# A change to a kernel

A Trainium2 kernel in raw Bass. Each change is traced through the code before it is run; then its result is given, and at the end why.

## The inputs

The reference program's inputs, by name, type and shape:

~~~text
x: float32 [16, 512, 512]
ctx_768: float32 [16, 120, 384]
g_xattn: float32 [1]
g_ffn: float32 [1]
L0_xattn_Wq: float32 [512, 512]
L0_xattn_bq: float32 [512]
L0_xattn_Wk: float32 [384, 512]
L0_xattn_bk: float32 [512]
L0_xattn_Wv: float32 [384, 512]
L0_xattn_bv: float32 [512]
L0_xattn_Wo: float32 [512, 512]
L0_xattn_bo: float32 [512]
L0_ffn_weight_q: int8 [512, 512]
L0_ffn_weight_scale: float32 [512]
L0_ffn_bias: float32 [512]
~~~

## The kernel

This version passes the check below. Parts that the changes do not touch are left out, as marked.

~~~python
from contextlib import ExitStack
import numpy as np
import concourse.bass as bass
from concourse import mybir
ALU = mybir.AluOpType
ACT = mybir.ActivationFunctionType
AX = mybir.AxisListType
F32 = mybir.dt.float32
F32R = mybir.dt.float32r
BF16 = mybir.dt.bfloat16
I8 = mybir.dt.int8
I32 = mybir.dt.int32
P = 128
HEADS = 16
DH = 32
ROWG = P // DH
BANK = 512
QRING = 5
LN_EPS = 1e-5
Q_EPS = 1e-6
Q_MAX = 127.0
MAGIC = 1.5 * 2.0 ** 23
def nth(n, per, k=0):
    return n * per + k + 1
def gated_layer(nc, x, x_t, ctx_t, consts_f32, consts_bf16, consts_pick, g_xattn, g_ffn, wq, bq, wk, bk, wv, bv, wo, bo,
                wq8, w_scale, w_bias, out):
    B, S, D = x.shape
    PAIRS, _, CT, KEYS2 = ctx_t.shape
    KEYS = KEYS2 // 2
    QT = S // P
    DT = D // P
    SCALE = float(DH) ** -0.5
    assert S == BANK and D == BANK and QT == 4 and DT == 4 and HEADS == DT * ROWG and B == 2 * PAIRS and B >= 4
    x_v = x.rearrange("b (t p) d -> b t p d", t=QT)
    out_v = out.rearrange("b (t p) d -> b t p d", t=QT)
    rstd_rows = nc.dram_tensor("rstd_rows", (2, S), F32).ap()
    rstd_v = rstd_rows.rearrange("h (t p) -> h p t", t=QT)
    with ExitStack() as ctx:
        def sb(name, shape, dt=F32):
            return ctx.enter_context(nc.sbuf_tensor(name, shape, dt))
        def ps(name, shape, dt=F32):
            return ctx.enter_context(nc.psum_tensor(name, shape, dt))
        def sem(name):
            return ctx.enter_context(nc.semaphore(name))
# ... lines 45 to 87 left out
        bank_a, bank_b = ps("bank_a", [P, BANK]), ps("bank_b", [P, BANK])
# ... lines 89 to 106 left out
        rows_ready = sem("rows_ready")
        x_stats, x_mean, x_pool = sem("x_stats"), sem("x_mean"), sem("x_pool")
        x_scaled, xt_hi_done, x_split = sem("x_scaled"), sem("xt_hi_done"), sem("x_split")
        ctx_hi_done, ctx_split = sem("ctx_hi_done"), sem("ctx_split")
        k_done, k_hi_done, k_split = sem("k_done"), sem("k_hi_done"), sem("k_split")
        q_done, q_hi_done, q_split = sem("q_done"), sem("q_hi_done"), sem("q_split")
        v_done, v_ready = sem("v_done"), sem("v_ready")
        a_done, max_done, max_split = sem("a_done"), sem("max_done"), sem("max_split")
        max_turned, max_copied = sem("max_turned"), sem("max_copied")
# ... lines 116 to 118 left out
        xb_ready = sem("xb_ready")
        proj_done, x1_ready = sem("proj_done"), sem("x1_ready")
        x1_stats, x1_mean, x1_pool = sem("x1_stats"), sem("x1_mean"), sem("x1_pool")
        cen_ready, amax_done, q_steps = sem("cen_ready"), sem("amax_done"), sem("q_steps")
# ... lines 123 to 132 left out
        REST = 5
        PAIR = 2 * DT
        STRIPS = [slice(r * DH, (r + 1) * DH) for r in range(ROWG)]
        def is_batch(n):
            return 0 <= n < B
        def keys_of(n):
            return slice((n % 2) * KEYS, (n % 2 + 1) * KEYS)
        def key_tiles(n):
            return n // 2, 2 * (n % 2), 2 * (n % 2) + 1
        def ring(n, j):
            return (n * DT + j) % QRING
        def x1_of(n):
            return x1 if n < B - 1 else xt
        def flat(tile):
            return tile[:].rearrange("p c n -> p (c n)")
        @block.sync
        def _(sp):
            def load(landed, dst, src):
                sp.dma_start(dst, src).then_inc(landed, 16)
            def rows(w):
                return w.rearrange("(c p) n -> p c n", p=P)
            def load_x(n, t):
                if n > 1 or t >= 2:
                    sp.wait_ge(x_stats, nth(n, QT, t) - 2)
                load(x_landed[t % 2], x_in[:, t % 2], x_v[n, t])
            def load_xt(n):
                if n > 0:
                    sp.wait_ge(x_split, nth(n - 1, DT, 3))
                load(xt_landed, xt[:], x_t[n])
            def store_rstd(n):
                sp.wait_ge(x_pool, nth(n, 2, 1))
                sp.dma_start(rstd_v[n % 2], ln_rstd[:], allow_slow_non_contiguous=True).then_inc(rstd_stored, 16)
            def load_rstd(n):
                sp.wait_ge(rstd_stored, 16 * (n + 1))
                if n > 0:
                    sp.wait_ge(x_scaled, nth(n - 1, DT, 3))
                load(rstd_landed, rstd_b[:], rstd_rows[n % 2].partition_broadcast(P))
            def load_residual(n, t):
                if n == B - 1:
                    sp.wait_ge(x_split, nth(n, DT, 3))
                elif n > 0:
                    sp.wait_ge(out_stored[t], 16 * n)
                else:
                    sp.wait_ge(wk_lo_done, CT)
                    sp.wait_ge(wq_mean, 1)
                load(r_landed[t] if n < B - 1 else last_landed[t], x1_of(n)[:, t], x_v[n, t])
            def load_ctx(pair):
                if pair > 0:
                    sp.wait_ge(ctx_split, pair)
                load(ctx_landed, ctx_sb[:], ctx_t[pair])
            def store(n, t):
                sp.wait_ge(out_ready, nth(n, QT, t))
                sp.dma_start(out_v[n, t], x1_of(n)[:, t]).then_inc(out_stored[t], 16)
            for t in range(QT):
                load(x0_landed[t], x0_stage[:, t], x_v[0, t])
            load(wq_landed, wq_stage[:], rows(wq))
            load_xt(0)
            load(bq_landed, bq_c[:], bq)
            load(bv_landed, bv_r[:], bv.partition_broadcast(P))
            load_x(1, 0)
            load_x(1, 1)
            store_rstd(0)
            load_rstd(0)
            load(ident_landed, ident_f[:], consts_f32)
            sp.wait_ge(x_stats, nth(0, QT, 3))
            load(wo_landed, wo_stage[:], rows(wo))
            load_x(1, 2)
            load_x(1, 3)
            sp.wait_ge(wq_lo_done, DT)
            load(wv_landed, wv_stage, rows(wv))
            store_rstd(1)
            load_xt(1)
            load_rstd(1)
            load(rest_landed, u_sb[:].bitcast(I32), rows(wq8))
            load(rest_landed, gbo_r[:], bo.partition_broadcast(P))
            load(rest_landed, gws_r[:], w_scale.partition_broadcast(P))
            load(rest_landed, gbias_r[:], w_bias.partition_broadcast(P))
            load(rest_landed, ident_b[:], consts_bf16)
            load_ctx(1)
            load_x(2, 0)
            load_x(2, 1)
            load_x(2, 2)
            load_x(2, 3)
            def step(i):
                e, m, n, f = i - 2, i - 1, i + 2, i + 3
                if is_batch(n):
                    load_xt(n)
                    store_rstd(n)
                if is_batch(e):
                    store(e, 1)
                if is_batch(n):
                    load_rstd(n)
                if is_batch(f):
                    load_x(f, 0)
                    load_x(f, 1)
                if is_batch(m):
                    load_residual(m, 1)
                if is_batch(e):
                    store(e, 2)
                if is_batch(m):
                    load_residual(m, 2)
                if is_batch(f):
                    load_x(f, 2)
                if is_batch(e):
                    store(e, 3)
                if is_batch(n) and n % 2 == 0 and n // 2 + 1 < PAIRS:
                    load_ctx(n // 2 + 1)
                if is_batch(f):
                    load_x(f, 3)
                if is_batch(m):
                    load_residual(m, 3)
                    store(m, 0)
                if i < B - 1:
                    load_residual(i, 0)
            for i in range(0, B):
                if i == B - 1:
                    for t in range(QT):
                        load_residual(i, t)
                step(i)
            for t in range(1, QT):
                store(B - 2, t)
            for t in range(QT):
                store(B - 1, t)
            for t in range(QT):
                sp.wait_ge(out_stored[t], 16 * B)
        @block.tensor
        def _(pe):
            PASSES = 3
            def three(out_ap, stat, mov, first=True, last=True):
                for p, (a, b) in enumerate(((0, 0), (0, 1), (1, 0))):
                    ins = pe.matmul(out_ap, stat[a], mov[b], start=first and p == 0, stop=last and p == PASSES - 1)
                return ins
            def project_q(n, j, bank):
                cols = slice(j * P, (j + 1) * P)
                for c in range(DT):
                    if j == 0:
                        pe.wait_ge(x_split, nth(n, DT, c))
                        if n == 0:
                            pe.wait_ge(wq_lo_done, c + 1)
                    ins = three(bank[:], (wq_hi[:, c, cols], wq_lo[:, c, cols]), (xt_hi[:, c], xt_lo[:, c]),
                                c == 0, c == DT - 1)
                ins.then_inc(q_done, 1)
            def project_k(pair, j, bank):
                pe.wait_ge(ctx_split, pair + 1)
                cols = slice(j * P, (j + 1) * P)
                for c in range(CT):
                    ins = three(bank[:, 0:KEYS2], (wk_hi[:, c, cols], wk_lo[:, c, cols]), (ctx_hi[:, c], ctx_lo[:, c]),
                                c == 0, c == CT - 1)
                ins.then_inc(k_done, 1)
            def project_v(n, bank):
                pe.wait_ge(ctx_split, n // 2 + 1)
                for c in range(CT):
                    ins = three(bank[0:KEYS, :], (ctx_hi[:, c, keys_of(n)], ctx_lo[:, c, keys_of(n)]),
                                (wv_hi[:, c], wv_lo[:, c]), c == 0, c == CT - 1)
                ins.then_inc(v_done, 1)
            def scores_by_query(n, j):
                pe.wait_ge(q_split, nth(n, DT, j))
                pe.wait_ge(k_split, nth(n // 2, DT, j))
                q = (q_hi, q_lo)
                k = (k_hi[n // 2 % 2], k_lo[n // 2 % 2])
                for t in range(QT):
                    for p, (a, b) in enumerate(((0, 0), (1, 0), (0, 1))):
                        for r in range(ROWG):
                            ins = pe.matmul(scores[:, r, t * KEYS:(t + 1) * KEYS],
                                            q[a][STRIPS[r], ring(n, j), t * P:(t + 1) * P],
                                            k[b][STRIPS[r], j, keys_of(n)], start=p == 0, stop=p == PASSES - 1)
                ins.then_inc(a_done, 1)
            def turn_max(n, bank):
                pe.wait_ge(max_split, nth(n, 2, 1))
                for t in range(QT):
                    ins = pe.transpose(bank[:, t * P:(t + 1) * P],
                                       neg_max[:, t * ROWG:(t + 1) * ROWG].rearrange("p r c -> p (r c)").bitcast(F32),
                                       ident_f[:])
                ins.then_inc(max_turned, 1)
            def scores_by_key(i, j):
                q = (q_hi, q_lo)
                k = (k_hi[i // 2 % 2], k_lo[i // 2 % 2])
                for p, (a, b) in enumerate(((0, 0), (0, 1), (1, 0))):
                    for r in range(ROWG):
                        pe.matmul(scores[0:KEYS, r], k[a][STRIPS[r], j, keys_of(i)], q[b][STRIPS[r], ring(i, j)],
                                  start=p == 0, stop=False)
                for r in range(ROWG):
                    rows = slice(r * DH, r * DH + PAIR)
                    ins = pe.matmul(scores[0:KEYS, r], pick[rows, j:j + 1].broadcast_to([PAIR, KEYS]), neg_max_t[rows],
                                    start=False, stop=True)
                ins.then_inc(s_done, 1)
            def attend(i, j):
                pe.wait_ge(p_ready, nth(i, DT, j))
                if i > 0 or j > 0:
                    pe.wait_ge(o_norm, nth(i, DT, j) - 1)
                for r in range(ROWG):
                    h = slice((j * ROWG + r) * DH, (j * ROWG + r + 1) * DH)
                    pe.matmul(pv_ps[STRIPS[r], :], v_sb[i % 3][0:KEYS, h], probs[0:KEYS, r], start=True, stop=True)
                for r in range(ROWG):
                    ins = pe.matmul(sum_ps[STRIPS[r], :], ones_f[0:KEYS, :], probs[0:KEYS, r], start=True, stop=True)
                ins.then_inc(pv_done, 1)
            def project_o(m, t, bank):
                toks = slice(t * P, (t + 1) * P)
                for c in range(DT):
                    ins = three(bank[:], (o_hi[:, c, toks], o_lo[:, c, toks]), (wo_hi[:, c], wo_lo[:, c]),
                                c == 0, c == DT - 1)
                ins.then_inc(proj_done, 1)
            def turn_z(m, h, bank):
                turned = bank[:].bitcast(BF16)
                for t in (2 * h, 2 * h + 1):
                    pe.wait_ge(z_ready, nth(m, QT, t))
                    for c in range(DT):
                        at = (t % 2) * D + c * P
                        ins = pe.transpose(turned[:, at:at + P], z_b[t % 2][:, c * P:(c + 1) * P], ident_b[:])
                ins.then_inc(z_turned, 1)
            def quantised_layer(m, t, bank):
                pe.wait_ge(zt_ready, nth(m, 2, t // 2))
                for c in range(DT):
                    ins = pe.matmul(bank[:], zt[:, t % 2, c], w8_b[:, c], start=c == 0, stop=c == DT - 1)
                ins.then_inc(ffn_done, 1)
            def step(i):
                e, m, b, n = i - 2, i - 1, i + 1, i + 2
                pair, k0, k1 = key_tiles(n)
                pe.wait_ge(max_copied, nth(i, 1))
                scores_by_key(i, 0)
                if is_batch(m):
                    pe.wait_ge(o_split, nth(m, DT, 3))
                    if is_batch(b):
                        pe.wait_ge(q_split, nth(b, DT, 0))
                    else:
                        pe.wait_ge(x1_ready, nth(e, QT, 3))
                    project_o(m, 0, bank_a)
                pe.wait_ge(v_ready, nth(i, 1))
                if is_batch(e):
                    pe.wait_ge(u_ready, nth(e, QT, 1))
                attend(i, 0)
                if is_batch(e):
                    turn_z(e, 1, bank_b)
                if is_batch(b):
                    scores_by_query(b, 0)
                    if is_batch(e):
                        pe.wait_ge(zt_ready, nth(e, 2, 1))
                    project_q(b, 1, bank_b)
                if is_batch(e):
                    pe.wait_ge(x1_ready, nth(m, QT, 0))
                    quantised_layer(e, 2, bank_a)
                if is_batch(b):
                    pe.wait_ge(max_done, nth(b, DT, 0))
                scores_by_key(i, 1)
                if is_batch(e):
                    if is_batch(b):
                        pe.wait_ge(q_split, nth(b, DT, 1))
                    quantised_layer(e, 3, bank_b)
                if is_batch(m):
                    if is_batch(e):
                        pe.wait_ge(u_ready, nth(e, QT, 2))
                    else:
                        pe.wait_ge(x1_ready, nth(m, QT, 0))
                    project_o(m, 1, bank_a)
                attend(i, 1)
                if is_batch(n):
                    if is_batch(e):
                        pe.wait_ge(u_ready, nth(e, QT, 3))
                    else:
                        pe.wait_ge(q_split, nth(b, DT, 1))
                    project_k(pair, k0, bank_b)
                if is_batch(b):
                    scores_by_query(b, 1)
                if is_batch(n):
                    if is_batch(m):
                        pe.wait_ge(x1_ready, nth(m, QT, 1))
                    else:
                        pe.wait_ge(q_split, nth(b, DT, 0))
                    project_k(pair, k1, bank_a)
                if is_batch(b):
                    if is_batch(n):
                        pe.wait_ge(k_split, nth(pair, DT, k0))
                    else:
                        pe.wait_ge(u_ready, nth(e, QT, 3))
                    project_q(b, 2, bank_b)
                if is_batch(b):
                    pe.wait_ge(max_done, nth(b, DT, 1))
                else:
                    pe.wait_ge(p_ready, nth(i, DT, 1))
                scores_by_key(i, 2)
                if is_batch(m):
                    if is_batch(n):
                        pe.wait_ge(k_split, nth(pair, DT, k1))
                    else:
                        pe.wait_ge(x1_ready, nth(m, QT, 1))
                    project_o(m, 2, bank_a)
                attend(i, 2)
                if is_batch(m):
                    if is_batch(b):
                        pe.wait_ge(q_split, nth(b, DT, 2))
                    else:
                        pe.wait_ge(u_ready, nth(e, QT, 3))
                    turn_z(m, 0, bank_b)
                if is_batch(b):
                    scores_by_query(b, 2)
                    if is_batch(m):
                        pe.wait_ge(zt_ready, nth(m, 2, 0))
                    else:
                        pe.wait_ge(q_split, nth(b, DT, 2))
                    project_q(b, 3, bank_b)
                if is_batch(m):
                    pe.wait_ge(x1_ready, nth(m, QT, 2))
                    quantised_layer(m, 0, bank_a)
                if is_batch(b):
                    pe.wait_ge(max_done, nth(b, DT, 2))
                else:
                    pe.wait_ge(p_ready, nth(i, DT, 2))
                scores_by_key(i, 3)
                if is_batch(m):
                    pe.wait_ge(u_ready, nth(m, QT, 0))
                    project_o(m, 3, bank_a)
                attend(i, 3)
                if is_batch(b):
                    scores_by_query(b, 3)
                if is_batch(n):
                    pe.wait_ge(q_split, nth(b, DT, 3))
                    project_v(n, bank_b)
                    if is_batch(m):
                        pe.wait_ge(x1_ready, nth(m, QT, 3))
                    else:
                        pe.wait_ge(k_split, nth(pair, DT, k1))
                    project_q(n, 0, bank_a)
                if is_batch(b):
                    if is_batch(n):
                        pe.wait_ge(v_ready, nth(n, 1))
                    else:
                        pe.wait_ge(q_split, nth(b, DT, 3))
                    turn_max(b, bank_b)
                if is_batch(m):
                    pe.wait_ge(o_norm, nth(i, DT, 3))
                    quantised_layer(m, 1, pv_ps)
            pe.wait_ge(consts_ready, 4)
            pe.wait_ge(wq_landed, 16)
            for c in range(DT):
                ins = pe.matmul(pv_ps[:], mean_of, wq_stage[:, c], start=c == 0, stop=c == DT - 1)
            ins.then_inc(wq_mean, 1)
            pe.wait_ge(wk_lo_done, CT)
            for j in range(DT):
                project_k(0, j, scores[:, j])
            project_q(0, 0, bank_a)
            project_q(0, 1, bank_b)
            scores_by_query(0, 0)
            project_q(0, 2, sum_ps)
            pe.wait_ge(max_done, nth(0, DT, 0))
            scores_by_query(0, 1)
            pe.wait_ge(wq_centred, DT)
            project_q(0, 3, pv_ps)
            pe.wait_ge(max_done, nth(0, DT, 1))
            scores_by_query(0, 2)
            pe.wait_ge(wv_lo_done, CT)
            project_v(0, bank_a)
            pe.wait_ge(q_split, nth(0, DT, 1))
            project_v(1, bank_b)
            pe.wait_ge(max_done, nth(0, DT, 2))
            scores_by_query(0, 3)
            pe.wait_ge(v_ready, nth(0, 1))
            project_q(1, 0, bank_a)
            pe.wait_ge(v_ready, nth(1, 1))
            pe.wait_ge(ident_landed, 16)
            turn_max(0, bank_b)
            pe.wait_ge(pick_ready, 1)
            step(0)
# ... lines 495 to 505 left out
            project_o(m, 2, scores[:, 2])
            pe.wait_ge(x1_ready, nth(e, QT, 3))
            quantised_layer(e, 2, bank_a)
            project_o(m, 3, scores[:, 3])
# ... lines 510 to 521 left out
        def _(act):
            def load(landed, dst, src):
                act.dma_start(dst, src).then_inc(landed, 16)
            def high_x(n, c):
                act.wait_ge(x_scaled, nth(n, DT, c))
                if n > 0:
                    act.wait_ge(q_done, nth(n - 1, DT, 3))
                act.activation(xt_hi[:, c], xt[:, c], ACT.Copy).then_inc(xt_hi_done, 1)
            def high_ctx(pair):
                act.wait_ge(ctx_landed, 16 * (pair + 1))
                if pair > 0:
                    act.wait_ge(v_done, nth(2 * pair - 1, 1))
                act.activation(flat(ctx_hi), flat(ctx_sb), ACT.Copy).then_inc(ctx_hi_done, 1)
            def high_k(pair, j, bank):
                act.wait_ge(k_done, nth(pair, DT, j))
                act.activation(k_hi[pair % 2][:, j], bank[:, 0:KEYS2], ACT.Identity,
                               bias=bk_c[:, j:j + 1]).then_inc(k_hi_done, 1)
            def high_q(n, j, bank):
                act.wait_ge(q_done, nth(n, DT, j))
                act.activation(q_hi[:, ring(n, j)], bank[:], ACT.Identity, bias=bq_c[:, j:j + 1]).then_inc(q_hi_done, 1)
            def copy_max(n, bank):
                act.wait_ge(max_turned, nth(n, 1))
                act.activation(neg_max_t[:], bank[:], ACT.Copy).then_inc(max_copied, 1)
            def exponentials(i, j):
                act.wait_ge(s_done, nth(i, DT, j))
                if i > 0 or j > 0:
                    act.wait_ge(pv_done, nth(i, DT, j) - 1)
                act.activation(probs[0:KEYS], scores[0:KEYS], ACT.Exp, scale=SCALE).then_inc(p_ready, 1)
            def log_sums(i, j):
                act.wait_ge(pv_done, nth(i, DT, j))
                if i > 0 or j > 0:
                    act.wait_ge(o_norm, nth(i, DT, j) - 1)
                act.activation(inv_sum[:], sum_ps[:], ACT.Ln).then_inc(log_done, 1)
            def invert_sums(i, j):
                act.wait_ge(log_done, nth(i, DT, j))
                act.activation(inv_sum[:], inv_sum[:], ACT.Exp, scale=-1.0).then_inc(inv_ready, 1)
            def high_o(i, j):
                act.wait_ge(o_norm, nth(i, DT, j))
                if i > 0:
                    act.wait_ge(proj_done, nth(i - 1, QT, 3))
                act.activation(o_hi[:, j], on[:, j], ACT.Copy).then_inc(o_hi_done, 1)
            def centre(m, t):
                act.wait_ge(x1_mean, nth(m, QT, t))
                if m > 0 or t >= 2:
                    act.wait_ge(z_ready, nth(m, QT, t) - 2)
                act.activation(cen[t % 2][:], x1_of(m)[:, t], ACT.Identity, scale=-1.0,
                               bias=x1_mv[:, t, 0:1]).then_inc(cen_ready, 1)
            def integers(m, t):
                act.wait_ge(scaled, nth(m, QT, t))
                if m > 0 or t >= 2:
                    act.wait_ge(z_turned, nth(m, 2, t // 2) - 1)
                act.activation(z_b[t % 2][:], cen[t % 2][:], ACT.Copy, bias=-MAGIC).then_inc(z_ready, 1)
            def copy_zt(m, h, bank):
                act.wait_ge(z_turned, nth(m, 2, h))
                if m > 0 or h > 0:
                    act.wait_ge(ffn_done, nth(m, QT, 2 * h) - 1)
                act.activation(zt[:].rearrange("p t c s -> p (t c s)"), bank[:].bitcast(BF16), ACT.Copy).then_inc(zt_ready, 1)
            def step(i):
                e, m, b, n = i - 2, i - 1, i + 1, i + 2
                pair, k0, k1 = key_tiles(n)
                exponentials(i, 0)
                if is_batch(n) and n % 2 == 0:
                    high_ctx(n // 2)
                if is_batch(m):
                    centre(m, 0)
                log_sums(i, 0)
                if is_batch(e):
                    copy_zt(e, 1, bank_b)
                invert_sums(i, 0)
                if is_batch(b):
                    high_q(b, 1, bank_b)
                exponentials(i, 1)
                if is_batch(m):
                    centre(m, 1)
                log_sums(i, 1)
                invert_sums(i, 1)
                if is_batch(n):
                    high_k(pair, k0, bank_b)
                    high_k(pair, k1, bank_a)
                if is_batch(m):
                    integers(m, 0)
                    integers(m, 1)
                if is_batch(b):
                    high_q(b, 2, bank_b)
                exponentials(i, 2)
                if is_batch(m):
                    centre(m, 2)
                log_sums(i, 2)
                if is_batch(m):
                    copy_zt(m, 0, bank_b)
                invert_sums(i, 2)
                if is_batch(b):
                    high_q(b, 3, bank_b)
                if is_batch(n):
                    for c in range(DT):
                        high_x(n, c)
                exponentials(i, 3)
                high_o(i, 0)
                high_o(i, 1)
                if is_batch(m):
                    centre(m, 3)
                log_sums(i, 3)
                invert_sums(i, 3)
                high_o(i, 2)
                high_o(i, 3)
                if is_batch(m):
                    integers(m, 2)
                    integers(m, 3)
                if is_batch(n):
                    high_q(n, 0, bank_a)
                if is_batch(b):
                    copy_max(b, bank_b)
            load(gates_landed, gates[:, 0:1], g_xattn.partition_broadcast(P))
            load(gates_landed, gates[:, 1:2], g_ffn.partition_broadcast(P))
            load(wk_landed, wk_stage, wk.rearrange("(c p) n -> p c n", p=P))
            load(ctx_landed, ctx_sb[:], ctx_t[0])
            load(bk_landed, bk_c[:], bk)
            load(picks_landed, picks[:], consts_pick)
            act.wait_ge(gates_landed, 32)
            act.activation(gates[:], gates[:], ACT.Tanh).then_inc(gates_ready, 1)
            act.preload_act_table_set("natural_log_exp_and_others")
            act.wait_ge(wk_landed, 16)
            for c in range(CT):
                act.activation(wk_hi[:, c], wk_stage[:, c], ACT.Copy).then_inc(wk_hi_done, 1)
            high_ctx(0)
            for c in range(DT):
                act.wait_ge(wq_centred, c + 1)
                act.activation(wq_hi[:, c], wq_stage[:, c], ACT.Copy).then_inc(wq_hi_done, 1)
            act.wait_ge(bk_landed, 16)
            for j in range(DT):
                high_k(0, j, scores[:, j])
            act.wait_ge(picks_landed, 16)
            act.activation(pick[:], picks[:], ACT.Copy).then_inc(pick_ready, 1)
            for c in range(DT):
                high_x(0, c)
            act.wait_ge(bq_landed, 16)
            high_q(0, 0, bank_a)
            high_q(0, 1, bank_b)
            high_q(0, 2, sum_ps)
            act.wait_ge(wv_landed, 16)
            for c in range(CT):
                act.activation(wv_hi[:, c], wv_stage[:, c], ACT.Copy).then_inc(wv_hi_done, 1)
            high_q(0, 3, pv_ps)
            for c in range(DT):
                high_x(1, c)
            act.wait_ge(wo_gated, 1)
            act.activation(flat(wo_hi), flat(wo_stage), ACT.Copy).then_inc(wo_hi_done, 1)
            high_q(1, 0, bank_a)
            copy_max(0, bank_b)
            act.wait_ge(wv_lo_done, CT)
            for i in range(0, B):
                if i == 1:
                    act.wait_ge(wo_lo_done, 1)
                step(i)
            e, m = B - 2, B - 1
            centre(m, 0)
            copy_zt(e, 1, bank_b)
            centre(m, 1)
            integers(m, 0)
            integers(m, 1)
            centre(m, 2)
            copy_zt(m, 0, bank_b)
            centre(m, 3)
            integers(m, 2)
            integers(m, 3)
            copy_zt(m, 1, scores[:, 0])
        @block.vector
        def _(dve):
            def x_statistics(n, t):
                if n == 0:
                    dve.wait_ge(x0_landed[t], 16)
                    tile = x0_stage[:, t]
                else:
                    dve.wait_ge(x_landed[t % 2], 16 * (2 * (n - 1) + t // 2 + 1))
                    tile = x_in[:, t % 2]
                dve.bn_stats(ln_stats[:, t], tile).then_inc(x_stats, 1)
                dve.wait_ge(x_stats, nth(n, QT, t))
                dve.bn_aggr(ln_mv[:, t], ln_stats[:, t]).then_inc(x_mean, 1)
            def low_x(n, c):
                dve.wait_ge(xt_hi_done, nth(n, DT, c))
                dve.tensor_tensor(xt_lo[:, c], xt[:, c], xt_hi[:, c].bitcast(F32), ALU.subtract).then_inc(x_split, 1)
            def low_ctx(pair):
                dve.wait_ge(ctx_hi_done, pair + 1)
                dve.tensor_tensor(flat(ctx_lo), flat(ctx_sb), flat(ctx_hi).bitcast(F32), ALU.subtract).then_inc(ctx_split, 1)
            def low_k(pair, j, bank):
                dve.wait_ge(k_hi_done, nth(pair, DT, j))
                dve.scalar_tensor_tensor(out=k_lo[pair % 2][:, j], in0=bank[:, 0:KEYS2], scalar=bk_c[:, j:j + 1],
                                         in1=k_hi[pair % 2][:, j].bitcast(F32), op0=ALU.add,
                                         op1=ALU.subtract).then_inc(k_split, 1)
            def low_q(n, j, bank):
                dve.wait_ge(q_hi_done, nth(n, DT, j))
                dve.scalar_tensor_tensor(out=q_lo[:, ring(n, j)], in0=bank[:], scalar=bq_c[:, j:j + 1],
                                         in1=q_hi[:, ring(n, j)].bitcast(F32), op0=ALU.add,
                                         op1=ALU.subtract).then_inc(q_split, 1)
            def bias_v(n, bank):
                dve.wait_ge(v_done, nth(n, 1))
                dve.tensor_tensor(v_sb[n % 3][0:KEYS], bank[0:KEYS], bv_r[0:KEYS], ALU.add).then_inc(v_ready, 1)
            def maxima(n, j):
                if j == 0 and n > 0:
                    dve.wait_ge(max_split, nth(n - 1, 2, 1))
                dve.wait_ge(a_done, nth(n, DT, j))
                dve.tensor_reduce(row_max[:].rearrange("p (t r) j -> p r t j", r=ROWG)[:, :, :, j],
                                  scores[:, :, 0:QT * KEYS].rearrange("p r (t k) -> p r t k", t=QT),
                                  AX.X, ALU.max).then_inc(max_done, 1)
            def split_max(n):
                dve.wait_ge(max_done, nth(n, DT, 3))
                dve.tensor_scalar(neg_max[:, :, 0:DT], row_max[:], -1.0, None, ALU.mult).then_inc(max_split, 1)
                dve.wait_ge(max_split, nth(n, 2, 0))
                dve.scalar_tensor_tensor(out=neg_max[:, :, DT:PAIR], in0=row_max[:], scalar=-1.0,
                                         in1=neg_max[:, :, 0:DT].bitcast(F32), op0=ALU.mult,
                                         op1=ALU.subtract).then_inc(max_split, 1)
            def normalise_o(i, j):
                dve.wait_ge(inv_ready, nth(i, DT, j))
                if i > 0:
                    dve.wait_ge(o_split, nth(i - 1, DT, j))
                dve.tensor_tensor(on[:, j], pv_ps[:], inv_sum[:], ALU.mult).then_inc(o_norm, 1)
            def residual(m, t, bank):
                dve.wait_ge(proj_done, nth(m, QT, t))
                dve.wait_ge(xb_ready, nth(m, QT, t))
                dve.tensor_tensor(x1_of(m)[:, t], bank[:], x1_of(m)[:, t], ALU.add).then_inc(x1_ready, 1)
            def x1_statistics(m, t):
                dve.wait_ge(x1_ready, nth(m, QT, t))
                dve.bn_stats(x1_stat[:, t], x1_of(m)[:, t]).then_inc(x1_stats, 1)
                dve.wait_ge(x1_stats, nth(m, QT, t))
                dve.bn_aggr(x1_mv[:, t], x1_stat[:, t]).then_inc(x1_mean, 1)
            def quant_max(m, t):
                dve.wait_ge(cen_ready, nth(m, QT, t))
                dve.tensor_reduce(q_amax[:, t:t + 1], cen[t % 2][:], AX.X, ALU.max,
                                  apply_absolute_value=True).then_inc(amax_done, 1)
            def quant_factors(m, h):
                two = slice(2 * h, 2 * h + 2)
                dve.wait_ge(amax_done, nth(m, QT, 2 * h + 1))
                dve.wait_ge(x1_pool, nth(m, 4, 2 * h + 1))
                dve.tensor_tensor(q_top[:, two], q_amax[:, two], x1_rstd[:, two], ALU.mult).then_inc(q_steps, 1)
                dve.wait_ge(q_steps, nth(m, 8, 4 * h))
                dve.tensor_scalar(q_xs[:, two], q_top[:, two], Q_EPS, 1.0 / Q_MAX, ALU.max,
                                  ALU.mult).then_inc(q_steps, 1)
                dve.wait_ge(q_steps, nth(m, 8, 4 * h + 1))
                dve.reciprocal(q_rec[:, two], q_xs[:, two]).then_inc(q_steps, 1)
                dve.wait_ge(q_steps, nth(m, 8, 4 * h + 2))
                dve.scalar_tensor_tensor(out=q_mul[:, two], in0=q_rec[:, two], scalar=-1.0, in1=x1_rstd[:, two],
                                         op0=ALU.mult, op1=ALU.mult).then_inc(q_steps, 1)
            def quant_round(m, t):
                dve.wait_ge(q_steps, nth(m, 8, 4 * (t // 2) + 3))
                dve.tensor_scalar(cen[t % 2][:], cen[t % 2][:], q_mul[:, t:t + 1], MAGIC, ALU.mult,
                                  ALU.add).then_inc(scaled, 1)
            def dequantise(m, t, bank):
                dve.wait_ge(ffn_done, nth(m, QT, t))
                if m > 0 or t > 0:
                    dve.wait_ge(out_ready, nth(m, QT, t) - 1)
                dve.scalar_tensor_tensor(out=u_sb[:], in0=bank[:], scalar=q_xs[:, t:t + 1], in1=gws_r[:],
                                         op0=ALU.mult, op1=ALU.mult).then_inc(u_ready, 1)
            def step(i):
                e, m, b, n, f = i - 2, i - 1, i + 1, i + 2, i + 3
                pair, k0, k1 = key_tiles(n)
                if is_batch(b):
                    low_q(b, 0, bank_a)
                if is_batch(e):
                    dequantise(e, 1, pv_ps)
                if is_batch(n) and n % 2 == 0:
                    low_ctx(n // 2)
                if is_batch(f):
                    x_statistics(f, 0)
                if is_batch(m):
                    residual(m, 0, bank_a)
                    x1_statistics(m, 0)
                if is_batch(b):
                    maxima(b, 0)
                normalise_o(i, 0)
                if is_batch(b):
                    low_q(b, 1, bank_b)
                if is_batch(e):
                    dequantise(e, 2, bank_a)
                if is_batch(f):
                    x_statistics(f, 1)
                if is_batch(e):
                    dequantise(e, 3, bank_b)
                if is_batch(m):
                    residual(m, 1, bank_a)
                    x1_statistics(m, 1)
                    quant_max(m, 0)
                    quant_max(m, 1)
                    quant_factors(m, 0)
                if is_batch(n):
                    low_k(pair, k0, bank_b)
                if is_batch(b):
                    maxima(b, 1)
                if is_batch(n):
                    low_k(pair, k1, bank_a)
                normalise_o(i, 1)
                if is_batch(m):
                    quant_round(m, 0)
                    quant_round(m, 1)
                if is_batch(b):
                    low_q(b, 2, bank_b)
                if is_batch(f):
                    x_statistics(f, 2)
                if is_batch(m):
                    residual(m, 2, bank_a)
                    x1_statistics(m, 2)
                    quant_max(m, 2)
                if is_batch(b):
                    maxima(b, 2)
                normalise_o(i, 2)
                if is_batch(b):
                    low_q(b, 3, bank_b)
                if is_batch(m):
                    dequantise(m, 0, bank_a)
                if is_batch(n):
                    for c in range(DT):
                        low_x(n, c)
                if is_batch(f):
                    x_statistics(f, 3)
                if is_batch(m):
                    residual(m, 3, bank_a)
                    x1_statistics(m, 3)
                    quant_max(m, 3)
                if is_batch(b):
                    maxima(b, 3)
                    split_max(b)
                normalise_o(i, 3)
                if is_batch(n):
                    bias_v(n, bank_b)
                if is_batch(m):
                    quant_factors(m, 1)
                    quant_round(m, 2)
                    quant_round(m, 3)
            dve.memset(half_neg[:], -0.5).then_inc(consts_ready, 1)
            dve.memset(mean_of, 1.0 / D).then_inc(consts_ready, 1)
            dve.memset(ones_f[:], 1.0).then_inc(consts_ready, 1)
            dve.memset(neg_max[:].bitcast(F32), 0.0).then_inc(consts_ready, 1)
            for t in range(QT):
                x_statistics(0, t)
            low_ctx(0)
            dve.wait_ge(wq_mean, 1)
            for c in range(DT):
                dve.tensor_tensor(wq_stage[:, c], wq_stage[:, c], pv_ps[:], ALU.subtract).then_inc(wq_centred, 1)
            for c in range(DT):
                dve.wait_ge(wq_hi_done, c + 1)
                dve.tensor_tensor(wq_lo[:, c], wq_stage[:, c], wq_hi[:, c].bitcast(F32), ALU.subtract).then_inc(wq_lo_done, 1)
            dve.wait_ge(bk_landed, 16)
            for j in range(DT):
                low_k(0, j, scores[:, j])
            for c in range(DT):
                low_x(0, c)
            for t in range(QT):
                x_statistics(1, t)
            dve.wait_ge(bq_landed, 16)
            low_q(0, 0, bank_a)
            low_q(0, 1, bank_b)
            maxima(0, 0)
            low_q(0, 2, sum_ps)
            dve.wait_ge(gates_ready, 1)
            dve.wait_ge(wo_landed, 16)
            dve.tensor_scalar(flat(wo_stage), flat(wo_stage), gates[:, 0:1], None, ALU.mult).then_inc(wo_gated, 1)
            maxima(0, 1)
            low_q(0, 3, pv_ps)
            for c in range(DT):
                low_x(1, c)
            maxima(0, 2)
            dve.wait_ge(bv_landed, 16)
            bias_v(0, bank_a)
            bias_v(1, bank_b)
            for t in range(QT):
                x_statistics(2, t)
            maxima(0, 3)
            split_max(0)
            dve.wait_ge(rest_landed, 16 * REST)
            dve.tensor_scalar(gbo_r[:], gbo_r[:], gates[:, 0:1], None, ALU.mult)
            dve.tensor_scalar(gws_r[:], gws_r[:], gates[:, 1:2], None, ALU.mult)
            dve.tensor_scalar(gbias_r[:], gbias_r[:], gates[:, 1:2], None, ALU.mult)
            dve.tensor_copy(flat(w8_b), w8_stage).then_inc(rows_ready, 1)
            dve.wait_ge(rows_ready, 1)
            dve.wait_ge(wo_lo_done, 1)
            for i in range(0, B):
                step(i)
            e, m = B - 2, B - 1
            dequantise(e, 1, pv_ps)
            residual(m, 0, scores[:, 0])
            x1_statistics(m, 0)
            residual(m, 1, scores[:, 1])
            x1_statistics(m, 1)
            quant_max(m, 0)
            dequantise(e, 2, bank_a)
            quant_max(m, 1)
            residual(m, 2, scores[:, 2])
            x1_statistics(m, 2)
            quant_factors(m, 0)
            quant_round(m, 0)
            quant_round(m, 1)
            dequantise(e, 3, sum_ps)
            residual(m, 3, scores[:, 3])
            x1_statistics(m, 3)
            quant_max(m, 2)
            quant_max(m, 3)
            quant_factors(m, 1)
            quant_round(m, 2)
            quant_round(m, 3)
            dequantise(m, 0, bank_a)
            dequantise(m, 1, pv_ps)
            dequantise(m, 2, bank_a)
            dequantise(m, 3, sum_ps)
        @block.gpsimd
        def _(pool):
            def x_rstds(n):
                pool.wait_ge(x_mean, nth(n, QT, 3))
                if n > 0:
                    pool.wait_ge(rstd_stored, 16 * n)
                pool.tensor_scalar(ln_var[:], ln_mv[:, :, 1], LN_EPS, 1.0, ALU.add, ALU.mult).then_inc(x_pool, 1)
                pool.wait_ge(x_pool, nth(n, 2, 0))
                pool.tensor_tensor(ln_rstd[:], ln_var[:], half_neg[:], ALU.pow).then_inc(x_pool, 1)
            def scale_x(n, c):
                pool.wait_ge(rstd_landed, 16 * (n + 1))
                pool.wait_ge(xt_landed, 16 * (n + 1))
                pool.tensor_tensor(xt[:, c], xt[:, c], rstd_b[:], ALU.mult).then_inc(x_scaled, 1)
            def x1_rstds(m, h):
                two = slice(2 * h, 2 * h + 2)
                pool.wait_ge(x1_mean, nth(m, QT, 2 * h + 1))
                pool.tensor_scalar(x1_var[:, two], x1_mv[:, two, 1], LN_EPS, 1.0, ALU.add, ALU.mult).then_inc(x1_pool, 1)
                pool.wait_ge(x1_pool, nth(m, 4, 2 * h))
                pool.tensor_tensor(x1_rstd[:, two], x1_var[:, two], half_neg[:, two], ALU.pow).then_inc(x1_pool, 1)
            def bias_x(n, t):
                if n < B - 1:
                    pool.wait_ge(r_landed[t], 16 * (n + 1))
                else:
                    pool.wait_ge(last_landed[t], 16)
                pool.tensor_tensor(x1_of(n)[:, t], x1_of(n)[:, t], gbo_r[:], ALU.add).then_inc(xb_ready, 1)
            def low_o(i, j):
                pool.wait_ge(o_hi_done, nth(i, DT, j))
                pool.tensor_tensor(o_lo[:, j], on[:, j], o_hi[:, j].bitcast(F32), ALU.subtract).then_inc(o_split, 1)
            def bias_x1(m, t):
                pool.wait_ge(cen_ready, nth(m, QT, t))
                pool.tensor_tensor(x1_of(m)[:, t], x1_of(m)[:, t], gbias_r[:], ALU.add).then_inc(x1b_ready, 1)
            def add_out(m, t):
                pool.wait_ge(x1b_ready, nth(m, QT, t))
                pool.wait_ge(u_ready, nth(m, QT, t))
                pool.tensor_tensor(x1_of(m)[:, t], x1_of(m)[:, t], u_sb[:], ALU.add).then_inc(out_ready, 1)
            def step(i):
                e, m, n, f = i - 2, i - 1, i + 2, i + 3
                if is_batch(e):
                    add_out(e, 1)
                if is_batch(n):
                    scale_x(n, 0)
                    scale_x(n, 1)
                if is_batch(m):
                    bias_x1(m, 0)
                    bias_x(m, 1)
                if is_batch(e):
                    add_out(e, 2)
                    add_out(e, 3)
                if is_batch(m):
                    x1_rstds(m, 0)
                    bias_x1(m, 1)
                    bias_x(m, 2)
                if is_batch(n):
                    scale_x(n, 2)
                    scale_x(n, 3)
                if is_batch(m):
                    bias_x(m, 3)
                    bias_x1(m, 2)
                    add_out(m, 0)
                low_o(i, 0)
                low_o(i, 1)
                if is_batch(m):
                    x1_rstds(m, 1)
                low_o(i, 2)
                if is_batch(m):
                    bias_x1(m, 3)
                if is_batch(f):
                    x_rstds(f)
                low_o(i, 3)
                if i < B - 1:
                    bias_x(i, 0)
                else:
                    for t in range(QT):
                        bias_x(i, t)
# ... lines 998 to 1028 left out
def kernel(x, ctx_768, g_xattn, g_ffn, L0_xattn_Wq, L0_xattn_bq, L0_xattn_Wk, L0_xattn_bk, L0_xattn_Wv, L0_xattn_bv,
# ... lines 1030 to 1033 left out
    def c(a):
        return np.ascontiguousarray(a)
    x, ctx_768 = np.asarray(x), np.asarray(ctx_768)
    B, KEYS, DC = ctx_768.shape
    DT = x.shape[2] // P
    ctx_t = c(ctx_768.reshape(B // 2, 2, KEYS, DC // P, P).transpose(0, 4, 3, 1, 2).reshape(B // 2, P, DC // P, 2 * KEYS))
    x_t = c(x.reshape(B, x.shape[1], DT, P).transpose(0, 3, 2, 1))
    def columns(v):
        return c(np.asarray(v).reshape(-1, P).T)
    arrays = dict(
        x=c(x), x_t=x_t, ctx_t=ctx_t, consts_f32=np.eye(P, dtype=np.float32), consts_bf16=np.eye(P, dtype=ml_dtypes.bfloat16),
        consts_pick=np.tile(np.eye(DT, dtype=np.float32), (P // DT, 1)),
# ... lines 1046 to 1050 left out
    aps = {n: nc.dram_tensor(f"in_{n}", a.shape, mybir.dt.from_np(a.dtype), kind="ExternalInput").ap()
           for n, a in arrays.items()}
    aps["out"] = nc.dram_tensor("out_x", x.shape, F32, kind="ExternalOutput").ap()
# ... lines 1054 to 1057 left out
~~~

## The check

Each version is built for the chip and then run in the instruction-level simulator with its race detector on. The run must end, and the outputs must be finite and agree with the reference within bounds. A version can fail by a data race, a semaphore race, a deadlock, NaN or inf, wrong values, a read of memory that it has not written, or a refusal by the build. The simulator fills memory that was never written with NaN and refuses most reads of bytes that still belong to an earlier tile.

## Change 1, to the kernel above

~~~diff
--- before.py
+++ after.py
@@ -215,16 +215,16 @@
             load_x(2, 3)
             def step(i):
                 e, m, n, f = i - 2, i - 1, i + 2, i + 3
-                if is_batch(n):
-                    load_xt(n)
-                    store_rstd(n)
-                if is_batch(e):
-                    store(e, 1)
-                if is_batch(n):
-                    load_rstd(n)
                 if is_batch(f):
                     load_x(f, 0)
                     load_x(f, 1)
+                if is_batch(n):
+                    store_rstd(n)
+                    load_xt(n)
+                if is_batch(e):
+                    store(e, 1)
+                if is_batch(n):
+                    load_rstd(n)
                 if is_batch(m):
                     load_residual(m, 1)
                 if is_batch(e):
@@ -352,15 +352,13 @@
                 scores_by_key(i, 0)
                 if is_batch(m):
                     pe.wait_ge(o_split, nth(m, DT, 3))
-                    if is_batch(b):
-                        pe.wait_ge(q_split, nth(b, DT, 0))
-                    else:
-                        pe.wait_ge(x1_ready, nth(e, QT, 3))
                     project_o(m, 0, bank_a)
                 pe.wait_ge(v_ready, nth(i, 1))
                 if is_batch(e):
                     pe.wait_ge(u_ready, nth(e, QT, 1))
                 attend(i, 0)
+                if is_batch(b):
+                    pe.wait_ge(v_ready, nth(b, 1))
                 if is_batch(e):
                     turn_z(e, 1, bank_b)
                 if is_batch(b):
@@ -445,19 +443,19 @@
                 if is_batch(b):
                     scores_by_query(b, 3)
                 if is_batch(n):
-                    pe.wait_ge(q_split, nth(b, DT, 3))
-                    project_v(n, bank_b)
                     if is_batch(m):
                         pe.wait_ge(x1_ready, nth(m, QT, 3))
                     else:
                         pe.wait_ge(k_split, nth(pair, DT, k1))
                     project_q(n, 0, bank_a)
+                    pe.wait_ge(q_split, nth(b, DT, 3))
+                    project_v(n, bank_b)
                 if is_batch(b):
                     if is_batch(n):
-                        pe.wait_ge(v_ready, nth(n, 1))
+                        pe.wait_ge(q_split, nth(n, DT, 0))
                     else:
-                        pe.wait_ge(q_split, nth(b, DT, 3))
-                    turn_max(b, bank_b)
+                        pe.wait_ge(x1_ready, nth(m, QT, 3))
+                    turn_max(b, bank_a)
                 if is_batch(m):
                     pe.wait_ge(o_norm, nth(i, DT, 3))
                     quantised_layer(m, 1, pv_ps)
@@ -582,11 +580,11 @@
                 exponentials(i, 0)
                 if is_batch(n) and n % 2 == 0:
                     high_ctx(n // 2)
+                if is_batch(e):
+                    copy_zt(e, 1, bank_b)
                 if is_batch(m):
                     centre(m, 0)
                 log_sums(i, 0)
-                if is_batch(e):
-                    copy_zt(e, 1, bank_b)
                 invert_sums(i, 0)
                 if is_batch(b):
                     high_q(b, 1, bank_b)
@@ -605,10 +603,9 @@
                     high_q(b, 2, bank_b)
                 exponentials(i, 2)
                 if is_batch(m):
+                    copy_zt(m, 0, bank_b)
                     centre(m, 2)
                 log_sums(i, 2)
-                if is_batch(m):
-                    copy_zt(m, 0, bank_b)
                 invert_sums(i, 2)
                 if is_batch(b):
                     high_q(b, 3, bank_b)
@@ -623,14 +620,14 @@
                 log_sums(i, 3)
                 invert_sums(i, 3)
                 high_o(i, 2)
+                if is_batch(n):
+                    high_q(n, 0, bank_a)
                 high_o(i, 3)
+                if is_batch(b):
+                    copy_max(b, bank_a)
                 if is_batch(m):
                     integers(m, 2)
                     integers(m, 3)
-                if is_batch(n):
-                    high_q(n, 0, bank_a)
-                if is_batch(b):
-                    copy_max(b, bank_b)
             load(gates_landed, gates[:, 0:1], g_xattn.partition_broadcast(P))
             load(gates_landed, gates[:, 1:2], g_ffn.partition_broadcast(P))
             load(wk_landed, wk_stage, wk.rearrange("(c p) n -> p c n", p=P))
@@ -696,6 +693,8 @@
                     tile = x_in[:, t % 2]
                 dve.bn_stats(ln_stats[:, t], tile).then_inc(x_stats, 1)
                 dve.wait_ge(x_stats, nth(n, QT, t))
+                if n > 0 and t == 0:
+                    dve.wait_ge(x_pool, nth(n - 1, 2, 0))
                 dve.bn_aggr(ln_mv[:, t], ln_stats[:, t]).then_inc(x_mean, 1)
             def low_x(n, c):
                 dve.wait_ge(xt_hi_done, nth(n, DT, c))
@@ -774,8 +773,6 @@
             def step(i):
                 e, m, b, n, f = i - 2, i - 1, i + 1, i + 2, i + 3
                 pair, k0, k1 = key_tiles(n)
-                if is_batch(b):
-                    low_q(b, 0, bank_a)
                 if is_batch(e):
                     dequantise(e, 1, pv_ps)
                 if is_batch(n) and n % 2 == 0:
@@ -839,6 +836,8 @@
                 if is_batch(b):
                     maxima(b, 3)
                     split_max(b)
+                if is_batch(n):
+                    low_q(n, 0, bank_a)
                 normalise_o(i, 3)
                 if is_batch(n):
                     bias_v(n, bank_b)
@@ -886,6 +885,7 @@
                 x_statistics(2, t)
             maxima(0, 3)
             split_max(0)
+            low_q(1, 0, bank_a)
             dve.wait_ge(rest_landed, 16 * REST)
             dve.tensor_scalar(gbo_r[:], gbo_r[:], gates[:, 0:1], None, ALU.mult)
             dve.tensor_scalar(gws_r[:], gws_r[:], gates[:, 1:2], None, ALU.mult)
~~~

### Trace

1. Hunks in order.
- SP `step`: `load_x(f, 0/1)` moves first, and `store_rstd(n)` goes ahead of `load_xt(n)`. Touches x_in, xt, ln_rstd, rstd_rows.
- PE, step start: the waits on `q_split(b,0)` and `x1_ready(e,3)` before `project_o(m, 0, bank_a)` go. `v_ready(b)` is added before `turn_z(e, 1, bank_b)`.
- PE, step end: `project_q(n,0,bank_a)` precedes `project_v(n,bank_b)`. `turn_max(b)` moves from bank_b to bank_a with new waits.
- ACT: `copy_zt(e,1)` and `copy_zt(m,0)` move earlier. `high_q(n,0)` precedes `high_o(i,3)`, and `copy_max(b, bank_a)` precedes `integers(m,2/3)`.
- DVE: `x_pool` wait before `bn_aggr` at t=0. `low_q(b,0)` leaves the step start, and `low_q(n,0)` enters before `normalise_o(i,3)`. `low_q(1,0)` joins the prologue.

2. SP, x_in. `load_x(f,0)` waits x_stats >= 4f-1. At i=0, f=3 this is 11, statistics (2,2), which the DVE prologue performs. `load_x(3,1)` waits for 12, statistics (2,3). In a middle step i=2, f=5, the values are 19 and 20, both from DVE step 1. Each target slot's earlier reader has finished, and its load has landed. Nothing in DVE step i-1 needs an SP item of step i, so no cycle forms.

3. SP, DRAM rows. Could `store_rstd(n)` overwrite `rstd_rows[n % 2]` while `load_rstd(n-2)` still reads it, now that `load_xt(n)` and its `x_split(n-1,3)` wait come later? `load_rstd(n-1)`, earlier on SP, waited `x_scaled(n-2,3)`, and `scale_x(n-2)` waited `rstd_landed` 16(n-1). That read had landed. For n=2, `load_rstd(1)` waits x_scaled 4. The xt overwrite itself keeps its x_split wait inside `load_xt`.

4. ln_rstd. `x_rstds(f)` waits rstd_stored 16f, that is, stores 0..f-1. `store_rstd(n)` with n=f-1 is issued in SP step i and needs x_pool 2n+2 from Pool step i-1. There is no loop.

5. The new `x_pool` wait. Statistics (n,0) wait for 2(n-1)+1.
- n=1 waits for 1. The preceding `low_x(0,c)` already depends on the stored rstd of batch 0, so at least 2 was reached.
- n=2 waits for 3. `low_x(1,c)` precedes it and implies `x_rstds(1)` in the same way.
- n=3 in step 0 waits for 5, `x_rstds(2)`. Its call lies in the omitted Pool prologue, and its printed inputs are x_mean 12 and rstd_stored 32, both produced before DVE step 0. Nothing more is claimed about that prologue.
- In a middle step i, `x_rstds(i+2)` is in Pool step i-1, behind `low_o(i-1,2)` and `bias_x1(i-2,3)`. These need nothing later than step i-1.
Later t follow in DVE order, so all four ln_mv columns are protected from overwrite.

6. bank_a at the step end. Does `turn_max(b, bank_a)` overwrite Q(n,0) before both readers finish? PE waits `q_split(n,0)`. `low_q` waits `q_hi_done`, so ACT's and DVE's reads are both complete. At i=B-2, n is no batch. bank_a last held `project_o(m,3)`, and the wait `x1_ready(m,3)` covers its reader.

7. bank_a at the next step start. `project_o(m,0,bank_a)` now lacks its q_split wait. The step begins with `max_copied(i)`, which is ACT's read of the turned maxima in bank_a, and turn_max(i) was itself behind `q_split(i+1,0)`. At i=B-1 the same copy closes it. Step 0 has no project_o. Its first bank_a write, `project_k(pair, k1, bank_a)`, waits `q_split(b,0)`. The prologue's turn and copy both still use bank_b, so they agree.

8. bank_b. `project_v(n,bank_b)` waits `q_split(b,3)`. The next step's b equals this n, and `v_ready(b)` stands before `turn_z(e,1)` and `project_q(b,1)`. At i=1, b=2, v_ready >= 3 comes from DVE step 0. At i=0, b=1, it is 2 from the prologue. At i=B-1 no `v_ready(b)` wait exists: is Q(B-1,3) in bank_b still being read when turn_z writes? In step B-2, `scores_by_query(b,3)` waited `q_split(b,3)` on the same PE queue, so it is closed.

9. A cycle at the step end? PE runs attend(i,3), queries(b,3), then project_q(n,0) on `x1_ready(m,3)` and x_split(n), or k_split in step 0. DVE runs maxima(b,3), split_max(b), then low_q(n,0), which needs ACT's `high_q(n,0)`. ACT reaches it after invert_sums(i,3) and high_o(i,2), which need pv_done(i,3), o_norm(i,2) and proj_done(m,3). None needs `normalise_o(i,3)`, which DVE issues afterwards. Then ACT's high_o(i,3) proceeds, and turn_max meets q_split(n,0) and max_split. copy_max follows, with no dependence on integers. At B-2, residual(m,3) precedes maxima(b,3), so that wait also resolves.

10. Moved copy_zt. `copy_zt(e,1)` needs z_turned from turn_z after attend(i,0), z_ready(e,3) from the previous ACT step, and ffn_done 4e+2 from the previous PE step. attend(i,0) needs u_ready(e,1), which DVE now reaches first. None of that needs `centre(m,0)`. `copy_zt(m,0)` needs attend(i,2) and q_split(b,2) (or u_ready(e,3)). DVE issues these before `quant_max(m,2)`, whose cen_ready comes from the delayed centre(m,2). Both close without a loop. zt is overwritten only after the ffn_done wait.

11. Ring and counts. `high_q(n,0)` takes slot (4i+8)%5, which equals the slot of (i,3). Its q_done(n,0) follows scores_by_key(i,3) on PE, and the Trainium skill's TensorE page says matmuls complete in program order. q_split order is (0,0..3),(1,0), then (1,1),(1,2),(1,3),(2,0), matching ACT and PE. At the end, low_q(B-1,0) runs in step B-3 and is not repeated. q_split 5 in the prologue needs high_q(1,0), which needs wo_gated and v_ready(0), both earlier on DVE.

12. neg_max_t is overwritten by copy_max(b) after max_turned(b), itself behind scores_by_key(i,3) on PE. The operands keep their shapes: bank_a is [128,512] fp32 like bank_b, so four 128-column transposes fill one bank. No space changes.

13. Forecast: no fault is found. The riskiest access is the turn of the maxima into bank_a over Q(n,0), closed by `pe.wait_ge(q_split, nth(n, DT, 0))`, with `max_copied` guarding the following project_o. The remaining doubt is the omitted Pool prologue and PE tail. A pass is expected.

Verdict before the run: it passes the check (chance of passing: 90 in 100).

### Result

The version passed the check. It also gave the right result on a Trainium2 chip.

## Why change 1 passed

A near version failed with a data race:

~~~text
PsumBankConflict: PSUM bank conflict (core 0): PE WRITE(bank_b) and the earlier DVE READ(bank_b) both use PSUM bank 7, partitions 0-31, and nothing orders them: the earlier instruction is DVE instruction #97 and engine PE is only synchronized with DVE instructions through #96.
Prior Instruction I-10448 : DVE TensorTensor wait:S[v_done]>=3 out=[dt.float32@v_sb2_set:[[512, 120], [1, 512]]] in=[dt.float32@bank_b_set:[[512, 120], [1, 512]], dt.float32@bv_r_set:[[512, 120], [1, 512]]] op=AluOpType.add  update:S[v_ready]++1
[cut]
~~~

From that version to this one:

~~~diff
--- before.py
+++ after.py
@@ -358,4 +358,6 @@
                     pe.wait_ge(u_ready, nth(e, QT, 1))
                 attend(i, 0)
+                if is_batch(b):
+                    pe.wait_ge(v_ready, nth(b, 1))
                 if is_batch(e):
                     turn_z(e, 1, bank_b)
~~~

The easiest place to break was bank_b at the step boundary. Before the change, at least two things held PE back until `bias_v` had read V out of bank_b: the `v_ready` wait before `turn_max(b, bank_b)`, and `low_q(b, 0, bank_a)` issued after `bias_v`, so that `q_split(b,0)` implied the read. This change moves the turn to bank_a with other waits, and puts `low_q(n, 0, bank_a)` ahead of `bias_v(n, bank_b)`. Both covers are gone.

The line that keeps it right is `pe.wait_ge(v_ready, nth(b, 1))` after `attend(i, 0)`. The near version lacks only that line and its `if`. Its message names the DVE instruction waiting for `v_done` >= 3 and writing `v_sb2`: `bias_v(2, bank_b)`. The PE write is likely `project_q(2, 1, bank_b)` in step 1, where no `turn_z(e, 1, bank_b)` runs. PE was synchronised only through DVE #96, likely `normalise_o(0, 3)`, which `attend(1, 0)` reaches by `o_norm` >= 4; the reader is #97. With the line, PE needs `v_ready` >= 3.

The rule, from the message, is that two engines' accesses to one PSUM bank and partitions need an order. The Trainium skill's PSUM page states the same for bank and quadrant.

The trace in hindsight. No step in it fails. Step 8 decided it: it found the `v_ready` wait before `turn_z(e,1)` and `project_q(b,1)`, with 3 at i=1 and 2 at i=0, and covered i=B-1 by `q_split(b,3)`; all recount correctly. It did not say that both older covers were lost. Step 13 ranked the bank_a turn as riskiest, while the near run shows bank_b open without one wait. Step 5 rested partly on the left-out Pool prologue, and step 13 left the PE tail open as well; the passing simulator run settles both for that run, and the separate chip run gave the right result.

To carry over. When a bank's next use moves to another bank, or a reader is reordered behind the instruction whose semaphore used to cover it, find the next write to the old bank and check that a wait on that engine still implies the last read.
